# A change to a kernel

A Trainium2 kernel in Tile for eight cores. Each change is traced through the code before it is run; then its result is given, and at the end why.

## The inputs

From the reference program:

~~~python
kernel_name = 'mk_xattn_seq_d1_seqx_r2_51e4e8'
~~~

The reference program's inputs, by name, type and shape, before any split over the cores:

~~~text
x: bfloat16 [4, 2048, 640]
ctx_768: bfloat16 [4, 154, 384]
L0_xattn_Wq: bfloat16 [640, 640]
L0_xattn_Wk: bfloat16 [384, 640]
L0_xattn_Wv: bfloat16 [384, 640]
L0_xattn_Wq_ca: bfloat16 [4, 640]
L0_xattn_Wk_ca: bfloat16 [384, 640]
L0_xattn_Wv_ca: bfloat16 [384, 640]
L0_xattn_Wout: bfloat16 [640, 640]
L0_xattn_b_out: bfloat16 [640]
~~~

## The kernel

This version passes the check below.

~~~python
import ml_dtypes
import numpy as np
from concourse import mybir, bass
from concourse.libnrt import PhysicalAddress, get_dma_mask_from_physical, logical_to_physical_core_id
BATCH = ("core_a", "core_b")
F32 = mybir.dt.float32
BF = mybir.dt.bfloat16
ALU = mybir.AluOpType
AX = mybir.AxisListType
ACTF = mybir.ActivationFunctionType
H, NH, D, SK, CAD, S = 640, 8, 80, 150, 384, 2048
SC = float(1.0 / np.sqrt(80.0))
CQ = 193
PAIRS = [(j, h) for j in range(5) for h in range(NH) if max(128 * j, D * h) < min(128 * j + 128, D * h + D)]
JH = [[h for (jj, h) in PAIRS if jj == j] for j in range(5)]
JOFF = [PAIRS.index((j, JH[j][0])) for j in range(5)]
def input_shard_spec():
    return {"x": (BATCH, None, None), "ctx_768": (BATCH, None, None)}
def _consts():
    p = np.arange(128)
    m = np.zeros((128, 5, 8), np.float32)
    for j in range(5):
        for h in range(8):
            v = 128 * j + p - D * h
            m[:, j, h] = (v >= 0) & (v < D)
    mask2 = np.stack([((p // 4) % 8) == h for h in range(8)], 1).astype(np.float32)
    sel = np.zeros((128, 128), np.float32)
    for t in range(4):
        sel[t] = (p % 4) == t
    cb = np.concatenate([np.eye(128, dtype=np.float32), sel, m.reshape(128, 40), mask2], 1).astype(ml_dtypes.bfloat16)
    idx = np.linspace(0, CAD - 1, S).astype(np.int64)
    e = np.zeros((2, 98, 1024), np.float32)
    for half in range(2):
        for t in range(1024):
            w = t // 512
            c = idx[1024 * half + t] - 191 * half - 95 * w
            e[half, c, t] = 1.0
    return cb, e.astype(ml_dtypes.bfloat16)
def kernel(tc, ins, outs):
    nc = tc.nc
    out = outs[0]
    x, ctx = ins["x"], ins["ctx_768"]
    W = {k: ins["L0_xattn_" + k][:] if k == "b_out" else ins["L0_xattn_" + k][:, :] for k in ("Wq", "Wk", "Wv", "Wq_ca", "Wk_ca", "Wv_ca", "Wout", "b_out")}
    cb, e = _consts()
    grp = np.repeat(np.eye(32, dtype=np.float32), 4, axis=0)
    id_d = nc.inline_tensor(np.concatenate([np.eye(128, dtype=np.float32), grp], 1), name="const_i")
    cb_d = nc.inline_tensor(cb, name="const_b")
    e_d = nc.inline_tensor(e, name="const_e")
    pid = nc.sync.partition_id()
    half = nc.sync.snap(pid % 2)
    big = tc.sbuf_pool(name="big", bufs=1)
    work = tc.sbuf_pool(name="work", bufs=2)
    psA = tc.psum_pool(name="psA", bufs=2)
    psB = tc.psum_pool(name="psB", bufs=3)
    psU = tc.psum_pool(name="psU", bufs=1)
    with big as bp, work as wp, psA as pa, psB as pb, psU as pu:
        T = lambda shape, dt, name: bp.tile(shape, dt, name=name)
        NT = 8
        y = [T([128, H], BF, f"y{i}") for i in range(NT)]
        EN = mybir.EngineType
        early = tc.sbuf_pool(name="early", bufs=1)
        ep = early.__enter__()
        T2 = lambda shape, dt, name: ep.tile(shape, dt, name=name)
        ctx1 = T2([128, CAD], BF, "ctx1")
        ctx2 = T2([26, CAD], BF, "ctx2")
        can = T2([4, CAD], BF, "can")
        wqca = T2([4, H], BF, "wqca")
        cbt = T([128, cb.shape[1]], BF, "cbt")
        et = T([98, 1024], BF, "et")
        xT = T2([128, 5, 1024], BF, "xT")
        wq = T2([128, 5, H], BF, "wq")
        wqT = T2([128, 5, H], BF, "wqT")
        wk = T2([128, 3, 320], BF, "wk")
        wv = T2([128, 3, 320], BF, "wv")
        wkca = T2([128, 3, H], BF, "wkca")
        wvca = T2([128, 3, 320], BF, "wvca")
        wo = T([128, 5, H], BF, "wo")
        xb = T([128, NT, H], BF, "xb")
        bb = T([128, H], BF, "bb")
        wz = T2([128, 512], BF, "wz")
        mine, far = half * 320, 320 - half * 320
        def wload(t, w):
            nc.sync.dma_start(out=t[:], in_=w.rearrange("(k p) f -> p k f", p=128))
        def wcols(t, w, c0, n0=0):
            nc.sync.dma_start(out=t[:, :, n0:n0 + 320], in_=w[:, bass.ds(c0, 320)].rearrange("(k p) f -> p k f", p=128))
        tok0 = [half * 1024, half * 1024 + 512]
        def xtload(g):
            nc.sync.dma_start_transpose(out=xT[:, :, 512 * g:512 * g + 512], in_=x[0, bass.ds(tok0[g], 512), :])
        manual = tc.manual_schedule(engines={EN.PE, EN.Activation, EN.DVE, EN.Pool, EN.SP})
        manual.__enter__()
        idf_t = T([128, 160], F32, "idf")
        idf = idf_t[:, 0:128]
        nc.scalar.dma_start(out=cbt[:], in_=cb_d[:, :])
        nc.scalar.dma_start(out=wqca[:], in_=W["Wq_ca"])
        nc.scalar.dma_start(out=can[:], in_=ctx[0, 150:154, :])
        xtload(0)
        nc.scalar.dma_start(out=ctx1[:], in_=ctx[0, 0:128, :])
        nc.scalar.dma_start(out=ctx2[:], in_=ctx[0, 128:154, :])
        wcols(wq, W["Wq"], mine)
        wcols(wq, W["Wq"], far, 320)
        halfv = nc.vector.snap(nc.vector.partition_id() % 2)
        xtload(1)
        nc.sync.dma_start_transpose(out=wqT[:], in_=W["Wq"])
        wload(wkca, W["Wk_ca"])
        wcols(wk, W["Wk"], mine)
        wcols(wvca, W["Wv_ca"], mine)
        wcols(wv, W["Wv"], mine)
        nc.sync.dma_start(out=et[:], in_=e_d[bass.ds(half, 1), :, :].squeeze(0))
        nc.sync.dma_start(out=idf_t[:], in_=id_d[:, :])
        mask1 = cbt[:, 256:296].rearrange("p (j h) -> p j h", h=8)
        mask2 = cbt[:, 296:304]
        idb = cbt[:, 0:128]
        sel = cbt[0:4, 128:256]
        bank = lambda dt=F32, nm="pb": pb.tile([128, 512 if dt == F32 else 1024], dt, name="pb")
        nc.vector.memset(wz[:], 0.0)
        dummy = wp.tile([128, 1], F32, name="dummy")
        nc.scalar.activation(dummy[:], wz[:, 0:1], ACTF.Exp)
        encT = T2([128, 3, 288], BF, "encT")
        caT = T2([128, 3, 160], BF, "caT")
        xbt = T2([128, 16, 8, 32], BF, "xbt")
        vz = T([128, 10, 160], BF, "vz")
        pp = [T([128, 8, 160], BF, f"pp{i}") for i in range(2)]
        nc.gpsimd.memset(encT[:, :, 144:160], 0.0)
        nc.gpsimd.memset(caT[:], 0.0)
        nc.gpsimd.memset(xbt[:, 0:8], 0.0)
        nc.gpsimd.memset(xbt[:, 0:8, :, 24:25], 1.0)
        nc.gpsimd.memset(vz[:, 0:5], 0.0)
        for t in pp:
            nc.gpsimd.memset(t[:, :, 150:160], 0.0)
        ps = bank()
        for i in range(5):
            nc.tensor.matmul(ps[:], wz[:, 0:128], wz[:], start=True, stop=True)
        ps = bank(BF)
        for j in range(5):
            nc.tensor.transpose(ps[:, 4 * j:4 * j + 4], wqca[:, 128 * j:128 * j + 128], idb[0:4, 0:4])
        wbd = T2([128, 5, 8, 4], BF, "wbd")
        nc.vector.tensor_tensor(
            wbd[:], ps[:, 0:20].rearrange("p (j t) -> p j t", t=4).unsqueeze(2).to_broadcast([128, 5, 8, 4]),
            mask1.unsqueeze(3).to_broadcast([128, 5, 8, 4]), ALU.mult)
        ps = bank()
        nc.tensor.matmul(ps[:, 0:CAD], sel, can[:], start=True, stop=True)
        psca = ps
        cabd = T2([128, 8, CQ], BF, "cabd")
        def cabuild(h0, h1):
            nc.vector.tensor_tensor(
                cabd[:, h0:h1], psca[:, bass.ds(halfv * 191, CQ)].unsqueeze(1).to_broadcast([128, h1 - h0, CQ]),
                mask2[:, h0:h1].unsqueeze(2).to_broadcast([128, h1 - h0, CQ]), ALU.mult)
        cabd2 = cabd[:].rearrange("p h c -> p (h c)")
        mu = T([128, 1], F32, "mu")
        fence = T([128, 2], BF, "fence")
        kp = T([128, 4, 128], BF, "kp")
        kraw = T2([128, 2, 128], F32, "kraw")
        kfar = T2([128, 2, 128], F32, "kfar")
        qT = T([128, 5, 1024], BF, "qT")
        pca = {}
        def enctr():
            ps = bank(BF)
            ps3 = ps[:, 0:480].rearrange("p (k c) -> p k c", c=160)
            for k in range(3):
                nc.tensor.transpose(ps3[:, k, 0:128], ctx1[:, 128 * k:128 * k + 128], idb)
                nc.tensor.transpose(ps3[:, k, 128:154], ctx2[:, 128 * k:128 * k + 128], idb[0:26, 0:26])
            nc.vector.tensor_copy(encT[:, :, 0:150], ps3[:, :, 0:150])
            nc.vector.tensor_copy(caT[:, :, 150:154], ps3[:, :, 150:154])
            nc.vector.tensor_copy(encT[:, :, 160:288], encT[:, :, 0:128])
        def kprime(g):
            ps = bank()
            for k in range(5):
                for q in range(4):
                    nc.tensor.matmul(ps[32 * q:32 * q + 32, 0:128], wbd[:, k].rearrange("p h t -> p (h t)"),
                                     xT[:, k, 512 * g + 128 * q:512 * g + 128 * q + 128],
                                     start=(k == 0), stop=(k == 4), skip_group_check=True)
            if g == 0:
                for k in range(5):
                    for q in range(4):
                        nc.tensor.matmul(ps[32 * q:32 * q + 32, 128:129], wbd[:, k].rearrange("p h t -> p (h t)"),
                                         xT[:, k, 0:1], start=False, stop=(k == 4), skip_group_check=True)
                nc.vector.tensor_scalar(kp[:, g, :], ps[:, 0:128], ps[:, 128:129], SC, op0=ALU.subtract, op1=ALU.mult)
                nc.vector.tensor_copy(mu[:], ps[:, 128:129])
            else:
                nc.vector.tensor_scalar(kp[:, g, :], ps[:, 0:128], mu[:], SC, op0=ALU.subtract, op1=ALU.mult)
            nc.vector.tensor_copy(kraw[:, g, :], ps[:, 0:128])
        def kprime_far():
            nc.vector.tensor_scalar(kp[:, 2:4, :], kfar[:], mu[:], SC, op0=ALU.subtract, op1=ALU.mult)
        def quad(g, hp, mid=None):
            if hp == 0:
                pca[g] = ep.tile([128, 4, 8 * CQ], BF, name="pca", bufs=3)
            t = pca[g]
            ss = [pa.tile([128, 2, 512], F32, name="s") for _ in range(2)]
            for a in range(2):
                if a and mid:
                    mid()
                for q in range(2 * a, 2 * a + 2):
                    nc.tensor.matmul(ss[a][:, q % 2, 0:2 * CQ], kp[32 * q:32 * q + 32, g, :],
                                     cabd2[32 * q:32 * q + 32, 2 * CQ * hp:2 * CQ * hp + 2 * CQ], start=True, stop=True)
            for a in range(2):
                nc.scalar.activation(t[:, 2 * a:2 * a + 2, 2 * CQ * hp:2 * CQ * hp + 2 * CQ], ss[a][:, :, 0:2 * CQ], ACTF.Exp)
        held = {}
        def qproj(g, m, eng=None, k0=0, k1=5):
            if k0 == 0:
                held[g, m] = pu.tile([128, 512], F32, name="u") if (g, m) == (1, 2) else bank()
            ps = held[g, m]
            for k in range(k0, k1):
                nc.tensor.matmul(ps[:], wq[:, k, 128 * m:128 * m + 128], xT[:, k, 512 * g:512 * g + 512],
                                 start=(k == 0), stop=(k == 4))
            if k1 == 5 and eng != "later":
                qevac(g, m, eng)
        def qevac(g, m, eng=None):
            ps = held[g, m]
            if eng is None:
                nc.vector.tensor_copy(qT[:, m, 512 * g:512 * g + 512], ps[:])
            else:
                nc.scalar.copy(qT[:, m, 512 * g:512 * g + 512], ps[:])
        u = pu.tile([128, 512], F32, name="u")
        def xbproj(g):
            for a in range(2):
                ps = bank()
                p4 = ps[:].rearrange("p (t h x) -> p t h x", t=2, h=8)
                for t in range(2):
                    kt = 4 * g + 2 * a + t
                    for j in range(5):
                        n = len(JH[j])
                        nc.tensor.matmul(p4[:, t, JH[j][0]:JH[j][0] + n, 0:24], xT[:, j, 128 * kt:128 * kt + 128],
                                         bbk[:, JOFF[j]:JOFF[j] + n, :],
                                         start=(t == 0 and j == 0), stop=(j == 4), skip_group_check=True)
                nc.vector.tensor_copy(xbt[:, 4 * g + 2 * a:4 * g + 2 * a + 2, :, 0:24], p4[:, :, :, 0:24])
        def capv(g, h0=0, h1=8, q0=0, q1=4):
            for q in range(q0, q1):
                kt = 4 * g + q
                for h in range(h0, h1):
                    r = 32 * (h % 4)
                    nc.tensor.matmul(u[r:r + 32, CQ * (h // 4):CQ * (h // 4) + CQ], xbt[:, kt, h, :],
                                     pca[g][:, q, CQ * h:CQ * h + CQ],
                                     start=(kt == 0 and h < 4), stop=(kt == 15), skip_group_check=True)
        qd = tc.dram_tile([H, 512], BF, name="qd")
        qh = T([80, 8, 1024], BF, "qh")
        kh = T([80, 8, SK], BF, "kh")
        kT = T2([128, 3, SK], BF, "kT")
        def qmap():
            nc.sync.dma_start(out=qd[:, :].rearrange("(j p) t -> p j t", p=128), in_=qT[:, :, 0:512])
            nc.sync.dma_start(out=qh[:, :, 0:512], in_=qd[:, :].rearrange("(h d) t -> d h t", d=80))
        def remap(dst, src, j, heads):
            for h in heads:
                lo, hi = max(128 * j, D * h), min(128 * j + 128, D * h + D)
                nc.sync.dma_start(out=dst(h)[lo - D * h:hi - D * h], in_=src(j)[lo - 128 * j:hi - 128 * j])
        def qmap1(j):
            remap(lambda h: qh[:, h, 512:1024], lambda j: qT[:, j, 512:1024], j, JH[j])
        def kproj():
            ps = bank()
            for j in range(3):
                m = 128 if j < 2 else 64
                for k in range(3):
                    nc.tensor.matmul(ps[0:m, SK * j:SK * j + SK], wk[:, k, 128 * j:128 * j + m], encT[:, k, 0:SK],
                                     start=(j == 0 and k == 0), stop=(k == 2), skip_group_check=True)
            nc.vector.tensor_scalar_mul(kT[:, 0:2, :].rearrange("p j c -> p (j c)"), ps[:, 0:2 * SK], SC)
            nc.vector.tensor_scalar_mul(kT[0:64, 2, :], ps[0:64, 2 * SK:3 * SK], SC)
            for j in range(3):
                remap(lambda h: kh[:, h, :], lambda j: kT[:, j, :], j, [h for h in JH[j] if h < 4])
        k2 = T([128, 5, 4], F32, "k2")
        k2d = T([128, 5, 3], F32, "k2d")
        k2b = T([128, 5, 8, 3], BF, "k2b")
        bbk = T([128, 12, 24], BF, "bbk")
        def k2proj():
            ps = bank()
            pk = ps[:, 0:20].rearrange("p (j t) -> p j t", t=4)
            for j in range(5):
                for k in range(3):
                    nc.tensor.matmul(pk[:, j, :], wkca[:, k, 128 * j:128 * j + 128], caT[:, k, 150:154],
                                     start=(j == 0 and k == 0), stop=(k == 2), skip_group_check=True)
            nc.vector.tensor_scalar_mul(k2[:], pk, SC)
            nc.vector.tensor_tensor(k2d[:], k2[:, :, 0:3], k2[:, :, 3:4].to_broadcast([128, 5, 3]), ALU.subtract)
            nc.vector.tensor_tensor(k2b[:], k2d[:].unsqueeze(2).to_broadcast([128, 5, 8, 3]),
                                    mask1.unsqueeze(3).to_broadcast([128, 5, 8, 3]), ALU.mult)
        def bproj():
            ps = bank()
            pbm = ps[:, 0:120].rearrange("p (j x) -> p j x", x=24)
            for jo in range(5):
                for j in range(5):
                    nc.tensor.matmul(pbm[:, jo, :], wqT[:, j, 128 * jo:128 * jo + 128], k2b[:, j].rearrange("p h t -> p (h t)"),
                                     start=(jo == 0 and j == 0), stop=(j == 4), skip_group_check=True)
            for j in range(5):
                n = len(JH[j])
                nc.vector.tensor_tensor(
                    bbk[:, JOFF[j]:JOFF[j] + n, :], pbm[:, j, :].unsqueeze(1).to_broadcast([128, n, 24]),
                    mask1[:, j, JH[j][0]:JH[j][0] + n].unsqueeze(2).to_broadcast([128, n, 24]), ALU.mult)
        VC = [sorted({(128 * c) // 160, (128 * c + 127) // 160}) for c in range(10)]
        def vproj(cs, eng):
            ps = bank()
            off, cps = 0, []
            for c in cs:
                n = 80 * len(VC[c])
                st = (128 * c) % 160
                h0 = VC[c][0]
                for k in range(3):
                    nc.tensor.matmul(ps[:, off:off + n], encT[:, k, st:st + 128], wv[:, k, 80 * h0:80 * h0 + n],
                                     start=(c == cs[0] and k == 0), stop=(k == 2), skip_group_check=True)
                split = 160 - st if st else 128
                for i, h in enumerate(VC[c]):
                    lo, hi = (0, min(split, 128)) if i == 0 else (split, 128)
                    r = lo
                    while r < hi:
                        step = min(hi - r, {0: 128, 32: 32, 64: 64, 96: 32}[r])
                        cps.append((r, step, c, 80 * i, off + 80 * i))
                        r += step
                off += n
            for r, step, c, o, po in cps:
                if eng == "act":
                    nc.scalar.copy(vz[r:r + step, c, o:o + 80], ps[r:r + step, po:po + 80])
                else:
                    nc.vector.tensor_copy(vz[r:r + step, c, o:o + 80], ps[r:r + step, po:po + 80])
        v2 = T([128, 4, 80], BF, "v2")
        def v2proj():
            ps = bank()
            for k in range(3):
                nc.tensor.matmul(ps[:, 0:320], caT[:, k, 26:154], wvca[:, k, :], start=(k == 0), stop=(k == 2))
            nc.vector.tensor_copy(v2[96:128].rearrange("p h d -> p (h d)"), ps[96:128, 0:320])
        def v2place():
            for h in range(4):
                c, r = divmod(160 * h + 150, 128)
                nc.sync.dma_start(out=vz[r:r + 4, c, 0:80], in_=v2[124:128, h, :])
        def warm(n):
            ps = bank()
            for i in range(n):
                nc.tensor.matmul(ps[:], wz[:, 0:128], wz[:], start=True, stop=True)
        p2e = T([128, NT, 8, 4], F32, "p2e")
        s4 = T([98, 2, 8, 4], F32, "s4")
        nc.vector.memset(s4[:], 0.0)
        def expand(w):
            ps = bank()
            for i in range(4):
                nc.tensor.matmul(ps[:, 32 * i:32 * i + 32], et[:, 512 * w + 128 * i:512 * w + 128 * i + 128], p2[:, w, :],
                                 start=(i == 0), stop=True, skip_group_check=True)
            p3 = ps[:, 0:128].rearrange("p (i x) -> p i x", x=32)
            for a in range(2):
                o = halfv * 16 if a == 0 else 16 - halfv * 16
                nc.vector.tensor_copy(p2e[:, 4 * w:4 * w + 4, 4 * a:4 * a + 4, :].rearrange("p i h t -> p i (h t)"), p3[:, :, bass.ds(o, 16)])
        st = {}
        def score(i, a, now=True):
            tk = slice(128 * i, 128 * i + 128)
            if a == 0:
                st[i] = dict(nm=wp.tile([128, 8], F32, name="nm"), l=wp.tile([128, 8], F32, name="l"), rl=wp.tile([128, 8], F32, name="rl"),
                             PT=wp.tile([128, 10, 128], BF, name="PT"), O=wp.tile([128, 8, 80], BF, name="O"), OT=wp.tile([128, 5, 128], BF, name="OT"))
            nm, l = st[i]["nm"], st[i]["l"]
            if i == 0 and a == 0:
                s = [bank(), bank()]
            else:
                sp = pa.tile([128, 2, 512], F32, name="s")
                s = [sp[:, 0, :], sp[:, 1, :]]
                st[i][a, "pair"] = sp
            for k in range(4):
                nc.tensor.matmul(s[k // 2][:, SK * (k % 2):SK * (k % 2) + SK], qh[:, 4 * a + k, tk], kh[:, 4 * a + k, :],
                                 start=(k % 2 == 0), stop=(k % 2 == 1), skip_group_check=True)
            st[i][a] = s
            if now:
                rowmax(i, a)
        def rowmax(i, a, bs=(0, 1)):
            nm = st[i]["nm"]
            if (a, "pair") in st[i] and len(bs) == 2:
                nc.vector.tensor_reduce(nm[:, 4 * a:4 * a + 4], st[i][a, "pair"][:, :, 0:300].rearrange("p b (h k) -> p b h k", k=SK),
                                        AX.X, ALU.max, negate=True)
            else:
                for b in bs:
                    nc.vector.tensor_reduce(nm[:, 4 * a + 2 * b:4 * a + 2 * b + 2], st[i][a][b][:, 0:300].rearrange("p (h k) -> p h k", k=SK),
                                            AX.X, ALU.max, negate=True)
        def expo(i, a, k0=0, k1=4):
            P, nm, l, s = pp[i % 2], st[i]["nm"], st[i]["l"], st[i][a]
            for k in range(k0, k1):
                h = 4 * a + k
                nc.scalar.activation(P[:, h, 0:SK], s[k // 2][:, SK * (k % 2):SK * (k % 2) + SK], ACTF.Exp,
                                     bias=nm[:, h:h + 1], accum_out=l[:, h:h + 1])
        def pca_(i, a):
            P, l = pp[i % 2], st[i]["l"]
            hs = slice(4 * a, 4 * a + 4)
            nc.gpsimd.tensor_tensor(P[:, hs, 150:154], p2e[:, i, hs, :], l[:, hs].unsqueeze(2).to_broadcast([128, 4, 4]), ALU.mult)
        def xbadd(i):
            nc.gpsimd.tensor_tensor(xb[:, i, :], xb[:, i, :], bb[:], ALU.add)
        def ptr(i, a, part=None):
            PT = st[i]["PT"]
            Pf = pp[i % 2][:].rearrange("p h k -> p (h k)")
            if part != "copy":
                ps = st[i]["ptr"] = bank(BF)
                for c in range(5):
                    cc_ = 5 * a + c
                    nc.tensor.transpose(ps[:, 128 * c:128 * c + 128], Pf[:, 128 * cc_:128 * cc_ + 128], idb)
            ps = st[i]["ptr"]
            if part == "transpose":
                return
            if a:
                nc.vector.reciprocal(st[i]["rl"][:], st[i]["l"][:])
                nc.vector.tensor_copy(PT[:, 5:10, :].rearrange("p c t -> p (c t)"), ps[:, 0:640])
            else:
                nc.scalar.copy(PT[:, 0:5, :].rearrange("p c t -> p (c t)"), ps[:, 0:640])
        def pv(i, a):
            PT, O, rl, l = st[i]["PT"], st[i]["O"], st[i]["rl"], st[i]["l"]
            ps = bank()
            for c in range(5 * a, 5 * a + 5):
                n = 80 * len(VC[c])
                o = 80 * (VC[c][0] - 4 * a)
                nc.tensor.matmul(ps[:, o:o + n], PT[:, c, :], vz[:, c, 0:n], start=(c == 5 * a), stop=(c == 5 * a + 4), skip_group_check=True)
            nc.vector.tensor_tensor(O[:, 4 * a:4 * a + 4, :], ps[:, 0:320].rearrange("p (h d) -> p h d", d=80),
                                    rl[:, 4 * a:4 * a + 4].unsqueeze(2).to_broadcast([128, 4, 80]), ALU.mult)
        def otr(i):
            O, OT = st[i]["O"], st[i]["OT"]
            Of = O[:].rearrange("p h d -> p (h d)")
            ps, p2_ = bank(BF), pu.tile([128, 1024], BF, name="u")
            for j in range(5):
                o = p2_[:, 128 * (j - 3):128 * (j - 3) + 128] if j >= 3 else ps[:, 128 * j:128 * j + 128]
                nc.tensor.transpose(o, Of[:, 128 * j:128 * j + 128], idb)
            nc.vector.tensor_copy(OT[:, 0:3, :].rearrange("p c t -> p (c t)"), ps[:, 0:384])
            nc.scalar.copy(OT[:, 3:5, :].rearrange("p c t -> p (c t)"), p2_[:, 0:256])
        def wout(i, a):
            OT = st[i]["OT"]
            ps = pu.tile([128, 512], F32, name="u") if a else bank()
            for j in range(5):
                nc.tensor.matmul(ps[:, 0:320], OT[:, j, :], wo[:, j, 320 * a:320 * a + 320], start=(j == 0), stop=(j == 4))
            nc.vector.tensor_tensor(y[i][:, 320 * a:320 * a + 320], ps[:, 0:320], xb[:, i, 320 * a:320 * a + 320], ALU.add)
        LIMIT = 60.0
        camax = T2([128, 1], F32, "camax")
        kmax = T2([128, 1], F32, "kmax")
        okf = T2([1, 2], F32, "okf")
        oki = T2([1, 1], mybir.dt.int32, "oki")
        def guard():
            nc.vector.tensor_reduce(kmax[:], kp[:].rearrange("p g k -> p (g k)"), AX.X, ALU.max, apply_absolute_value=True)
            nc.vector.tensor_tensor(kmax[:], kmax[:], camax[:], ALU.mult)
        def guard2():
            ps = bank()
            nc.tensor.matmul(ps[0:1, 0:32], kmax[:], idf_t[:, 128:160], start=True, stop=True)
            nc.vector.tensor_reduce(okf[:, 0:1], ps[0:1, 0:32], AX.X, ALU.max)
            nc.vector.tensor_scalar(oki[:], okf[:, 0:1], LIMIT, None, op0=ALU.is_le)
        mx4 = T2([98, 4], F32, "mx4")
        mx1 = T2([98, 1], F32, "mx1")
        nmB = T2([98, 2, 128], BF, "nmB")
        pex = T2([128, CQ], BF, "pex")
        cah = T2([128, CQ], BF, "cah")
        kpg = T2([128, 128], BF, "kpg")
        xbh = T2([128, 4, 32], BF, "xbh")
        def exact(tp, sx):
            tph = tp[0:98, :].rearrange("p (w h x) -> p w h x", w=2, h=8)
            ps, acc = sx[:, 0, :], sx[:, 1, :]
            with tc.For_i(0, 8) as h:
                nc.vector.tensor_copy(cah[:], cabd[:, bass.ds(h, 1), :].squeeze(1))
                for w in range(2):
                    for q in range(4):
                        nc.tensor.matmul(ps[0:98, :], cah[32 * q:32 * q + 32, 95 * w:95 * w + 98],
                                         kp[32 * q:32 * q + 32].rearrange("p g k -> p (g k)"), start=True, stop=True)
                        nc.vector.tensor_reduce(mx4[:, q:q + 1], ps[0:98, :], AX.X, ALU.max)
                    nc.vector.tensor_reduce(mx1[:], mx4[:], AX.X, ALU.max, negate=True)
                    nc.vector.tensor_copy(nmB[:, w, :], mx1[:].to_broadcast([98, 128]))
                nc.tensor.matmul(acc[0:98, 0:64], wz[:, 0:98], wz[:, 0:64], start=True, stop=False, skip_group_check=True)
                with tc.For_i(0, 4) as g:
                    nc.vector.tensor_copy(kpg[:], kp[:, bass.ds(g, 1), :].squeeze(1))
                    nc.vector.tensor_copy(xbh[:], xbt[:, bass.ds(g * 4, 4), bass.ds(h, 1), :].squeeze(2))
                    for q in range(4):
                        nc.tensor.matmul(ps[:, 0:CQ], kpg[32 * q:32 * q + 32, :], cah[32 * q:32 * q + 32, :],
                                         start=True, stop=False, skip_group_check=True)
                        nc.tensor.matmul(ps[:, 0:98], nmB[:, 0, :], idb[0:98, 0:98], start=False, stop=False, skip_group_check=True)
                        nc.tensor.matmul(ps[:, 98:CQ], nmB[:, 1, :], idb[0:98, 3:98], start=False, stop=True, skip_group_check=True)
                        nc.scalar.activation(pex[:], ps[:, 0:CQ], ACTF.Exp)
                        for w in range(2):
                            nc.tensor.matmul(acc[0:98, 32 * w:32 * w + 32], pex[:, 95 * w:95 * w + 98], xbh[:, q, :],
                                             start=False, stop=False, skip_group_check=True)
                nc.vector.tensor_copy(tph[:, :, bass.ds(h, 1), :].squeeze(2), acc[0:98, 0:64].rearrange("p (w x) -> p w x", w=2))
        cabuild(0, 2)
        warm(2)
        kprime(0)
        warm(1)
        quad(0, 0)
        cabuild(2, 4)
        cabuild(4, 6)
        cabuild(6, 8)
        nc.vector.tensor_reduce(camax[:], psca[:, 0:CAD], AX.X, ALU.max, apply_absolute_value=True)
        enctr()
        qproj(0, 0, None, 0, 3)
        quad(0, 1)
        qproj(0, 0, None, 3, 5)
        qproj(0, 1, None, 0, 3)
        quad(0, 2)
        qproj(0, 1, None, 3, 5)
        qproj(0, 2, None, 0, 3)
        quad(0, 3)
        kprime(1)
        nc.gpsimd.tensor_copy(fence[:, 0:1], xT[:, 4, 1023:1024])
        nc.gpsimd.tensor_copy(fence[:, 1:2], wqT[:, 4, 639:640])
        with tc.collective(replica_groups=[list(range(8))], shared_outs=[kfar[:], xbt[:, 8:16], kh[:, 4:8, :], vz[:, 5:10, :]],
                           sems=4, stream="swap") as cx:
            def swap(dst, src, sem):
                for arm in tc.SwitchCoreId([EN.Pool], n=512):
                    rank = arm.logical % 8
                    tgt = logical_to_physical_core_id(arm.logical - rank + (rank ^ 1), arm.node_id_4, trn_type="TRN2")
                    pa_ = PhysicalAddress.from_phys(tgt)
                    cx.remote_dma(dst, src, remote_sem=sem, pid=pa_.pnc, routing_id=pa_.rid,
                                  dma_engine_mask=get_dma_mask_from_physical(arm.pa.phys, tgt))
            swap(kfar[:], kraw[:], cx.sems[0])
            cx.wait_inc(cx.sems[0], 16, acquire=[kfar[:]])
            qproj(0, 2, None, 3, 5)
            quad(1, 0, lambda: qproj(0, 3, None, 0, 2))
            qproj(0, 3, None, 2, 5)
            quad(1, 1)
            qproj(0, 4)
            qmap()
            quad(1, 2)
            k2proj()
            kproj()
            quad(1, 3)
            kprime_far()
            bproj()
            vproj((3, 4), "dve")
            quad(2, 0)
            xbproj(0)
            v2proj()
            quad(2, 1)
            xbproj(1)
            swap(kh[:, 4:8, :], kh[:, 0:4, :], cx.sems[2])
            swap(xbt[:, 8:16], xbt[:, 0:8], cx.sems[1])
            vproj((0, 1, 2), "dve")
            v2place()
            quad(2, 2)
            guard()
            capv(0)
            quad(2, 3, lambda: qproj(1, 0, None, 0, 2))
            swap(vz[:, 5:10, :], vz[:, 0:5, :], cx.sems[3])
            cx.wait_inc(cx.sems[1], 16, acquire=[xbt[:, 8:16]])
            cx.wait_inc(cx.sems[2], 16, acquire=[kh[:, 4:8, :]])
            cx.wait_inc(cx.sems[3], 16, acquire=[vz[:, 5:10, :]])
            qproj(1, 0, None, 2, 5)
            qmap1(0)
            nc.sync.dma_start(out=xb[:], in_=x[0, bass.ds(half * 1024, 1024), :].rearrange("(t p) f -> p t f", p=128))
            nc.sync.dma_start(out=bb[:], in_=W["b_out"].partition_broadcast(128))
            nc.sync.dma_start(out=wo[:, 0:2, :], in_=W["Wout"][bass.ds(mine, 256), :].rearrange("(k p) f -> p k f", p=128))
            nc.sync.dma_start(out=wo[0:64, 2, :], in_=W["Wout"][bass.ds(mine + 256, 64), :])
            nc.sync.dma_start(out=wo[64:128, 2, :], in_=W["Wout"][bass.ds(far, 64), :])
            nc.sync.dma_start(out=wo[:, 3:5, :], in_=W["Wout"][bass.ds(far + 64, 256), :].rearrange("(k p) f -> p k f", p=128))
            quad(3, 0)
            guard2()
            capv(1)
            quad(3, 1, lambda: qproj(1, 1, None, 0, 2))
            qproj(1, 1, None, 2, 3)
            ok = nc.values_load(oki[:], engines=[EN.PE, EN.Activation, EN.DVE, EN.Pool, EN.SP], skip_runtime_bounds_check_because="0/1 flag, only compared")
            quad(3, 2, lambda: qproj(1, 1, None, 3, 5))
            qmap1(1)
            capv(2, 0, 8, 0, 2)
            xbadd(0)
            xbadd(1)
            quad(3, 3, lambda: capv(2, 0, 8, 2, 4))
            score(0, 0)
            capv(3, 0, 4)
            capv(3, 4, 6)
        sx = pa.tile([128, 2, 512], F32, name="s")
        capv(3, 6, 8)
        us = T2([128, 2, 2, 98], F32, "us")
        rl2 = T([98, 2, 8], F32, "rl2")
        prod = T2([98, 2, 8, 24], F32, "prod")
        m2 = T([98, 2, 8], F32, "m2")
        e4 = T([98, 2, 8, 4], F32, "e4")
        l2 = T([98, 2, 8], F32, "l2")
        p2 = T([98, 2, 32], BF, "p2")
        tp = pu.tile([128, 512], F32, name="u")
        tv = tp[0:98, :].rearrange("p (w h x) -> p w h x", w=2, h=8)
        def s_rl(w):
            nc.vector.reciprocal(rl2[:, w], tv[:, w, :, 24])
        def s_prod(w):
            nc.vector.tensor_tensor(prod[:, w], tv[:, w, :, 0:24], rl2[:, w].unsqueeze(2).to_broadcast([98, 8, 24]), ALU.mult)
        def s_sum(w):
            nc.vector.tensor_reduce(s4[:, w, :, 0:3], prod[:, w].rearrange("p h (y t) -> p y t h", t=3), AX.X, ALU.add)
        def s_max(w):
            nc.vector.tensor_reduce(m2[:, w], s4[:, w], AX.X, ALU.max)
        def s_sub(w):
            nc.vector.tensor_tensor(e4[:, w], s4[:, w], m2[:, w].unsqueeze(2).to_broadcast([98, 8, 4]), ALU.subtract)
        def s_exp(w):
            nc.scalar.activation(e4[:, w], e4[:, w], ACTF.Exp)
        def s_l(w):
            nc.vector.tensor_reduce(l2[:, w], e4[:, w], AX.X, ALU.add)
        def s_rec(w):
            nc.vector.reciprocal(l2[:, w], l2[:, w])
        def s_p2(w):
            nc.vector.tensor_tensor(p2[:, w].rearrange("p (h t) -> p h t", t=4), e4[:, w], l2[:, w].unsqueeze(2).to_broadcast([98, 8, 4]), ALU.mult)
        uw = u[:, 0:2 * CQ].rearrange("p (a c) -> p a c", a=2)
        expo(0, 0, 0, 2)
        for w in range(2):
            nc.vector.tensor_copy(us[:, w], uw[:, :, 95 * w:95 * w + 98])
        expo(0, 0, 2, 4)
        score(0, 1)
        qproj(1, 4, "later", 0, 2)
        for w in range(2):
            for a in range(2):
                nc.tensor.transpose(tp[0:98, 256 * w + 128 * a:256 * w + 128 * a + 128], us[:, w, a, :], idf)
        with tc.If(ok >= 1, preferred_fallthrough_block=False) as safe:
            pass
        with safe.Else():
            exact(tp, sx)
        s_rl(0)
        s_rl(1)
        s_prod(0)
        s_prod(1)
        s_sum(0)
        s_max(0)
        s_sub(0)
        qproj(1, 4, "later", 2, 5)
        score(1, 0, False)
        qproj(1, 3, "later")
        expo(0, 1, 0, 3)
        qevac(1, 4, "act")
        qmap1(4)
        s_exp(0)
        rowmax(1, 0)
        expo(0, 1, 3, 4)
        expo(1, 0, 0, 2)
        s_l(0)
        s_rec(0)
        s_p2(0)
        s_sum(1)
        qproj(1, 2, "later", 0, 1)
        expand(0)
        score(1, 1)
        s_max(1)
        s_sub(1)
        qevac(1, 3, "act")
        qmap1(3)
        pca_(0, 0)
        pca_(0, 1)
        qproj(1, 2, "later", 1, 3)
        expo(1, 0, 2, 4)
        s_exp(1)
        ptr(0, 0)
        ptr(0, 1)
        qproj(1, 2, "later", 3, 5)
        s_l(1)
        s_rec(1)
        s_p2(1)
        pca_(1, 0)
        expo(1, 1)
        pca_(1, 1)
        pv(0, 0)
        pv(0, 1)
        qevac(1, 2)
        qmap1(2)
        expand(1)
        early.__exit__(None, None, None)
        late = tc.sbuf_pool(name="late", bufs=1)
        lp = late.__enter__()
        evA = [lp.tile([128, 3, H], BF, name=f"evA{i}") for i in range(NT)]
        evB = [lp.tile([128, 4, H], BF, name=f"evB{i}") for i in range(NT)]
        ov = out.rearrange("b (h t p) f -> p t (b h) f", h=2, p=128)
        with tc.collective(replica_groups=[list(range(8))], shared_outs=[t[:] for t in evA + evB], sems=2 * NT) as cc:
            def send(i, c0, c1, sA, sB):
                for arm in tc.SwitchCoreId([EN.Pool], n=512):
                    rank = arm.logical % 8
                    tgt = logical_to_physical_core_id(arm.logical - rank, arm.node_id_4, trn_type="TRN2")
                    pa_ = PhysicalAddress.from_phys(tgt)
                    if rank == 0:
                        if i == 0:
                            cc.wait_entry_barrier(synchronizes=[t[:] for t in evA + evB])
                        cc.wait_inc(sA, 3 * 16, acquire=[evA[i][:, :, c0:c1]])
                        cc.wait_inc(sB, 4 * 8, acquire=[evB[i][:, :, c0:c1]])
                    else:
                        dst = evA[i][:, rank - 1, c0:c1] if rank < 4 else evB[i][:, rank - 4, c0:c1]
                        cc.remote_dma(dst, y[i][:, c0:c1], remote_sem=sA if rank < 4 else sB, pid=pa_.pnc, routing_id=pa_.rid,
                                      dma_engine_mask=get_dma_mask_from_physical(arm.pa.phys, tgt))
                nc.sync.dma_start(out=ov[:, i, 0, c0:c1], in_=y[i][:, c0:c1], cond=(pid == 0))
                nc.sync.dma_start(out=ov[:, i, 1:4, c0:c1], in_=evA[i][:, :, c0:c1], cond=(pid == 0))
                nc.sync.dma_start(out=ov[:, i, 4:8, c0:c1], in_=evB[i][:, :, c0:c1], cond=(pid == 0))
            for i in range(1, NT + 1):
                n = i + 1 < NT
                if n:
                    score(i + 1, 0)
                if i < NT:
                    ptr(i, 0)
                otr(i - 1)
                if i < NT:
                    ptr(i, 1)
                if n:
                    expo(i + 1, 0)
                    pca_(i + 1, 0)
                    score(i + 1, 1)
                    expo(i + 1, 1)
                    pca_(i + 1, 1)
                    xbadd(i + 1)
                if i < NT:
                    pv(i, 0)
                wout(i - 1, 0)
                if i < NT:
                    pv(i, 1)
                wout(i - 1, 1)
                send(i - 1, 0, 640, cc.sems[2 * i - 2], cc.sems[2 * i - 1])
        manual.__exit__(None, None, None)
        late.__exit__(None, None, None)
~~~

## The check

Each version is built for the chip and then run in the instruction-level simulator with its race detector on. The run must end, and the outputs must be finite and agree with the reference within bounds. A version can fail by a data race, a semaphore race, a deadlock, NaN or inf, wrong values, a read of memory that it has not written, or a refusal by the build. The simulator fills memory that was never written with NaN and refuses most reads of bytes that still belong to an earlier tile. Tile gives a tile its slot at its first write; tiles of one tag take their slots in the order in which the code first writes them, while other ready work may be reordered; a deadlock over slots is found when the kernel is built.

## Change 1, to the kernel above

~~~diff
--- before.py
+++ after.py
@@ -115,16 +115,15 @@
         nc.vector.memset(wz[:], 0.0)
         dummy = wp.tile([128, 1], F32, name="dummy")
         nc.scalar.activation(dummy[:], wz[:, 0:1], ACTF.Exp)
-        encT = T2([128, 3, 288], BF, "encT")
+        encT = T2([128, 3, 160], BF, "encT")
         caT = T2([128, 3, 160], BF, "caT")
         xbt = T2([128, 16, 8, 32], BF, "xbt")
-        vz = T([128, 10, 160], BF, "vz")
+        vz = T([128, 10, 80], BF, "vz")
         pp = [T([128, 8, 160], BF, f"pp{i}") for i in range(2)]
         nc.gpsimd.memset(encT[:, :, 144:160], 0.0)
         nc.gpsimd.memset(caT[:], 0.0)
         nc.gpsimd.memset(xbt[:, 0:8], 0.0)
         nc.gpsimd.memset(xbt[:, 0:8, :, 24:25], 1.0)
-        nc.gpsimd.memset(vz[:, 0:5], 0.0)
         for t in pp:
             nc.gpsimd.memset(t[:, :, 150:160], 0.0)
         ps = bank()
@@ -161,7 +160,6 @@
                 nc.tensor.transpose(ps3[:, k, 128:154], ctx2[:, 128 * k:128 * k + 128], idb[0:26, 0:26])
             nc.vector.tensor_copy(encT[:, :, 0:150], ps3[:, :, 0:150])
             nc.vector.tensor_copy(caT[:, :, 150:154], ps3[:, :, 150:154])
-            nc.vector.tensor_copy(encT[:, :, 160:288], encT[:, :, 0:128])
         def kprime(g):
             ps = bank()
             for k in range(5):
@@ -282,31 +280,15 @@
                 nc.vector.tensor_tensor(
                     bbk[:, JOFF[j]:JOFF[j] + n, :], pbm[:, j, :].unsqueeze(1).to_broadcast([128, n, 24]),
                     mask1[:, j, JH[j][0]:JH[j][0] + n].unsqueeze(2).to_broadcast([128, n, 24]), ALU.mult)
-        VC = [sorted({(128 * c) // 160, (128 * c + 127) // 160}) for c in range(10)]
-        def vproj(cs, eng):
-            ps = bank()
-            off, cps = 0, []
-            for c in cs:
-                n = 80 * len(VC[c])
-                st = (128 * c) % 160
-                h0 = VC[c][0]
-                for k in range(3):
-                    nc.tensor.matmul(ps[:, off:off + n], encT[:, k, st:st + 128], wv[:, k, 80 * h0:80 * h0 + n],
-                                     start=(c == cs[0] and k == 0), stop=(k == 2), skip_group_check=True)
-                split = 160 - st if st else 128
-                for i, h in enumerate(VC[c]):
-                    lo, hi = (0, min(split, 128)) if i == 0 else (split, 128)
-                    r = lo
-                    while r < hi:
-                        step = min(hi - r, {0: 128, 32: 32, 64: 64, 96: 32}[r])
-                        cps.append((r, step, c, 80 * i, off + 80 * i))
-                        r += step
-                off += n
-            for r, step, c, o, po in cps:
-                if eng == "act":
-                    nc.scalar.copy(vz[r:r + step, c, o:o + 80], ps[r:r + step, po:po + 80])
-                else:
-                    nc.vector.tensor_copy(vz[r:r + step, c, o:o + 80], ps[r:r + step, po:po + 80])
+        def vproj():
+            ps = bank()
+            for k in range(3):
+                nc.tensor.matmul(ps[:, 0:320], encT[:, k, 0:128], wv[:, k, :], start=(k == 0), stop=(k == 2), skip_group_check=True)
+            for k in range(3):
+                for h in range(4):
+                    nc.tensor.matmul(ps[32 * h:32 * h + 32, 320:400], encT[:, k, 128:160], wv[:, k, 80 * h:80 * h + 80],
+                                     start=False, stop=(k == 2), skip_group_check=True)
+            nc.vector.tensor_copy(vz[:, 0:5, :].rearrange("p c d -> p (c d)"), ps[:, 0:400])
         v2 = T([128, 4, 80], BF, "v2")
         def v2proj():
             ps = bank()
@@ -315,8 +297,7 @@
             nc.vector.tensor_copy(v2[96:128].rearrange("p h d -> p (h d)"), ps[96:128, 0:320])
         def v2place():
             for h in range(4):
-                c, r = divmod(160 * h + 150, 128)
-                nc.sync.dma_start(out=vz[r:r + 4, c, 0:80], in_=v2[124:128, h, :])
+                nc.sync.dma_start(out=vz[32 * h + 22:32 * h + 26, 4, :], in_=v2[124:128, h, :])
         def warm(n):
             ps = bank()
             for i in range(n):
@@ -375,12 +356,15 @@
             nc.gpsimd.tensor_tensor(xb[:, i, :], xb[:, i, :], bb[:], ALU.add)
         def ptr(i, a, part=None):
             PT = st[i]["PT"]
-            Pf = pp[i % 2][:].rearrange("p h k -> p (h k)")
+            P = pp[i % 2]
             if part != "copy":
                 ps = st[i]["ptr"] = bank(BF)
                 for c in range(5):
-                    cc_ = 5 * a + c
-                    nc.tensor.transpose(ps[:, 128 * c:128 * c + 128], Pf[:, 128 * cc_:128 * cc_ + 128], idb)
+                    if c < 4:
+                        nc.tensor.transpose(ps[:, 128 * c:128 * c + 128], P[:, 4 * a + c, 0:128], idb)
+                    else:
+                        for h in range(4):
+                            nc.tensor.transpose(ps[32 * h:32 * h + 32, 512:640], P[:, 4 * a + h, 128:160], idb)
             ps = st[i]["ptr"]
             if part == "transpose":
                 return
@@ -390,14 +374,22 @@
             else:
                 nc.scalar.copy(PT[:, 0:5, :].rearrange("p c t -> p (c t)"), ps[:, 0:640])
         def pv(i, a):
-            PT, O, rl, l = st[i]["PT"], st[i]["O"], st[i]["rl"], st[i]["l"]
-            ps = bank()
-            for c in range(5 * a, 5 * a + 5):
-                n = 80 * len(VC[c])
-                o = 80 * (VC[c][0] - 4 * a)
-                nc.tensor.matmul(ps[:, o:o + n], PT[:, c, :], vz[:, c, 0:n], start=(c == 5 * a), stop=(c == 5 * a + 4), skip_group_check=True)
-            nc.vector.tensor_tensor(O[:, 4 * a:4 * a + 4, :], ps[:, 0:320].rearrange("p (h d) -> p h d", d=80),
-                                    rl[:, 4 * a:4 * a + 4].unsqueeze(2).to_broadcast([128, 4, 80]), ALU.mult)
+            PT, O, rl = st[i]["PT"], st[i]["O"], st[i]["rl"]
+            if a == 0:
+                st[i]["eo"] = [bank(), bank()]
+            eo = st[i]["eo"]
+            for p in range(2):
+                o = slice(80 * (2 * a + p), 80 * (2 * a + p) + 80)
+                for b in range(2):
+                    r = slice(32 * (2 * p + b), 32 * (2 * p + b) + 32)
+                    nc.tensor.matmul(eo[b][:, o], PT[r, 5 * a + 4, :], vz[r, 5 * a + 4, :], start=(a == 0 and p == 0), stop=False, skip_group_check=True)
+                for b in range(2):
+                    c = 5 * a + 2 * p + b
+                    nc.tensor.matmul(eo[b][:, o], PT[:, c, :], vz[:, c, :], start=False, stop=(a == 1 and p == 1), skip_group_check=True)
+            if a:
+                for b in range(2):
+                    nc.vector.tensor_tensor(O[:].rearrange("p (x b) d -> p b x d", b=2)[:, b], eo[b][:, 0:320].rearrange("p (h d) -> p h d", d=80),
+                                            rl[:].rearrange("p (x b) -> p b x", b=2)[:, b].unsqueeze(2).to_broadcast([128, 4, 80]), ALU.mult)
         def otr(i):
             O, OT = st[i]["O"], st[i]["OT"]
             Of = O[:].rearrange("p h d -> p (h d)")
@@ -409,7 +401,7 @@
             nc.scalar.copy(OT[:, 3:5, :].rearrange("p c t -> p (c t)"), p2_[:, 0:256])
         def wout(i, a):
             OT = st[i]["OT"]
-            ps = pu.tile([128, 512], F32, name="u") if a else bank()
+            ps = bank() if a else pu.tile([128, 512], F32, name="u")
             for j in range(5):
                 nc.tensor.matmul(ps[:, 0:320], OT[:, j, :], wo[:, j, 320 * a:320 * a + 320], start=(j == 0), stop=(j == 4))
             nc.vector.tensor_tensor(y[i][:, 320 * a:320 * a + 320], ps[:, 0:320], xb[:, i, 320 * a:320 * a + 320], ALU.add)
@@ -503,7 +495,6 @@
             quad(1, 3)
             kprime_far()
             bproj()
-            vproj((3, 4), "dve")
             quad(2, 0)
             xbproj(0)
             v2proj()
@@ -511,7 +502,7 @@
             xbproj(1)
             swap(kh[:, 4:8, :], kh[:, 0:4, :], cx.sems[2])
             swap(xbt[:, 8:16], xbt[:, 0:8], cx.sems[1])
-            vproj((0, 1, 2), "dve")
+            vproj()
             v2place()
             quad(2, 2)
             guard()
~~~

### Trace

1. Hunks in order.
 - `encT` shrinks to 160 columns; `vz` shrinks to `[128, 10, 80]`; the Pool memset of `vz[:, 0:5]` goes.
 - `enctr` loses the copy into `encT[:, :, 160:288]`.
 - `vproj` becomes one bank: 320 columns for keys 0..127 and 80 columns of 32-row blocks for keys 128..159, then one DVE copy.
 - `v2place` targets `vz[32h+22:32h+26, 4, :]`.
 - `ptr` makes four full transposes and four 32-row transposes per half.
 - `pv` holds two "pb" banks `eo` over both halves, uses K=32 and K=128 matmuls, and evacuates at `a == 1`.
 - `wout` swaps pools: half 0 takes "u", half 1 takes "pb".
 - The call `vproj((3, 4), "dve")` goes; `vproj((0, 1, 2), "dve")` becomes `vproj()`.

2. `encT`. Remaining readers are `kproj` (`encT[:, k, 0:SK]`, 0..149) and `vproj` (0:128, 128:160). The memset writes 144:160 and the DVE copy writes 0:150, in that program order with an overlap that Tile orders. Columns 150..159 are therefore zero and all 160 are written. No reader of 160:288 remains.

3. `vproj` PSUM. For k=0, `ps[:, 0:320]` has `start=True`, which clears the bits of the whole bank in all four quadrants; k=1,2 add. Next, k=0, h=0..3 write `ps[32h:32h+32, 320:400]` with `start=False`. Does that add to stale data? The Trainium skill (PSUM) says a matmul without first_mm overwrites where the bit is clear. Columns 320:400 were cleared and not written since, so k=0 overwrites and k=1,2 add. Each h owns one whole quadrant, so the per-quadrant bit setting does not reach another h. Width is 400 × 4 = 1600 bytes, inside 2 KiB. Operands: K=128 on both sides, M=32, output start 0/32/64/96, all legal column tiles.

4. Is the whole of `vz[:, 0:5]` written without the memset? The copy moves `ps[:, 0:400]` to 5 × 80 = 400 elements on 128 partitions. Columns 0:320 are written on all rows, and 320:400 by the four blocks. Chunk h (0..3) is head h keys 0..127; chunk 4 row 32h+r is head h key 128+r, and rows r=22..31 are zero from `encT`. Every byte has a writer.

5. `v2place`. `v2` row 124 comes from `caT` column 26+124 = 150, so rows 124..127 are keys 150..153. Key 150 is row 32h+22 of chunk 4. For h=3 this is rows 118..121, in bounds. Source and target are both `[4, 80]`. `v2proj()` is called before `vproj()`, and `v2place()` after it, so the DMA overwrite follows the copy as a tracked WAW dependency.

6. `vz` slot. Formerly the memset came before the collective; now `shared_outs` names `vz[:, 5:10, :]` before any local write. Could a peer write into an unassigned tile? `kh` is in the same position: its first local writes are the `remap` DMAs in `kproj`, inside the collective, and `kfar` has no local write at all, yet both are in that list. `vz` belongs to "big" with a name of its own and bufs=1, so no other tile shares the slot. The swap sends 5 × 80 elements to an equal shape, `cx.sems[3]` still waits for 16, and `acquire=[vz[:, 5:10, :]]` covers the later reads. No remaining local instruction writes 5:10.

7. `ptr`. For c=0..3, `P[:, 4a+c, 0:128]` goes to `ps[:, 128c:128c+128]`. For c=4, each h has in `[128, 32]`, identity `[128, 128]`, out `[32, 128]` at partitions 32h, columns 512:640. `out = in.T @ identity` gives K=128, M=32, N=128, so shapes agree and the output dtype is BF as the input. A 2-byte transpose always overwrites and has even unit-step runs here. After four h, all 128 rows of 512:640 are filled, so the 640-column evacuation reads only written bytes. The source columns 128:160 are written by `expo` (to 149), by `pca_` (150:154) and by the memset (154:160 zero). PT chunk 5a+4 row 32h+r is then head 4a+h key 128+r, matching `vz` chunk 5a+4.

8. `pv` head mapping. a=0,p=0,b=0: row block 0:32, chunk 0, columns 0:80 of `eo[0]`, head 0. a=0,p=1,b=1: rows 96:128, chunk 3, columns 80:160 of `eo[1]`, head 3. a=1,p=1,b=1: chunk 8, columns 240:320 of `eo[1]`, head 7. In general slot x=2a+p of bank b is head 2x+b. The evacuation views `O` and `rl` as `(x b)` with b=2, so slot x of b is head 2x+b. The two agree. Output, PSUM input and broadcast `rl` are each `[128, 4, 80]`.

9. `pv` bits. Only the first matmul into each `eo[b]` has `start=True`; it is K=32 but M=128, so all quadrants are cleared. Later column slots overwrite on first touch, and the K=128 matmul adds. Columns 0:320 are all written when a=1 ends.

10. Can row tiles collide in a bank? The Trainium skill (PSUM) warns that different row tiles writing one bank × quadrant collide. The order is rows 0→`eo[0]`, rows 32→`eo[1]`, full→`eo[0]`, full→`eo[1]`, rows 64→`eo[0]`, rows 96→`eo[1]`, full, full. Adjacent row tiles hit different banks. Between the row 0 and row 64 writes to `eo[0]` stand two full-array matmuls that need every row group, so those two cannot be running side by side. A full matmul after a row tile into one bank reuses that tile's row group, and the skill states that MATMULs start and complete in program order. Across halves, a=0 also ends with full matmuls. This closes, with some residue: the skill does not give the exact case of a row tile followed by a full tile.

11. Slots of "pb" (3) at the prologue. Allocation order: the two `score(0, 0)` banks, `qproj(1, 4)`, `qproj(1, 3)`, `expand(0)`, `ptr(0, 0)`, `ptr(0, 1)`, `eo[0]`, `eo[1]`, `expand(1)`. Before `pv(0, 0)`, `qevac(1, 4)`, `qevac(1, 3)`, the `expand(0)` copies and both `ptr` evacuations have been issued on ACT or DVE, none waiting for `pv`. Two slots come free for `eo`, and `expand(1)` takes the third or an `eo` slot after its DVE product. No other bank is requested between the two halves of `pv(0)`.

12. Slots in the loop, i=1. "pb": ptr(1,0), otr(0), ptr(1,1), eo0, eo1, wout(0,1). The evacuations of the first three precede `pv(1, 0)` on ACT and DVE. Between the halves only `wout(0, 0)` allocates, and it takes "u", which `otr(0)`'s ACT copy released. wout(0,1) can take the third slot. Next trip, ptr(2,0) needs one `eo` slot or wout's: the DVE products and add are issued by then. i=4 repeats this. i=8 has only otr(7) and wout(7,1) on "pb", and otr then wout(7,0) on "u". No cycle.

13. DVE order: `wout(i-1, 0)`'s add stands before the `pv(i, 1)` products, and PE issues `wout(i-1, 0)` before `pv(i, 1)`, so the queues agree. `rl` is written in `ptr(i, 1)`, before both products. `O` is first written in `pv(i, 1)`, in i order, and read by `otr(i)` on the next trip. DVE reads `eo[b]` only after that bank's last matmul, a dependency Tile tracks.

14. Leftover names: `VC` was used only in the old `vproj` and `pv`; `Pf` only in `ptr`. Both are gone with their uses. SBUF only shrinks.

15. Weighing. No fault was found. The riskiest new access is the K=32 matmul into `eo[b]` beside other row tiles; it is closed by the alternation `eo[b][:, o]` with the full matmuls between pairs. The two banks held over `pv` are the next risk, closed by `ps = bank() if a else pu.tile(...)`. The forecast is that the run ends with matching values.

Verdict before the run: it passes the check (chance of passing: 85 in 100).

### Result

The version failed with a data race.

~~~text
concourse.bass_interp.WorkerRaceCondition: Worker process crashed during simulation: 1 (exit code 1), 2 (exit code 1), 3 (exit code 1), 4 (exit code 1), 5 (exit code 1), 6 (exit code 1), 7 (exit code 1), 8 (exit code 1)
Worker 1 raised bass_rust.PsumBankConflict: PSUM bank conflict (core 0): PE WRITE(pb_3069) and the earlier PE WRITE(pb_3069) both use PSUM bank 4, partitions 0-31, and nothing orders them: the earlier instruction is PE instruction #937 and engine PE is only synchronized with PE instructions through #931. PSUM collision: two Tensor Engine matmuls from different row tiles (stationary operands at SBUF partitions 0 and 64, tiling mode 32x128) write the same PSUM bank quadrant (partitions 0-127 and 0-127) without ordering. The PE array runs different row tiles of one tiling mode concurrently; on tr [cut]
Prior Instruction I-3071 :  PE Matmult wait:S[DMAHW0_88]>=64 out=[dt.float32@pb_3069_set:[[512, 128], [1, 80]]] in=[dt.bfloat16@vz_166_set+320:[[800, 32], [1, 80]], dt.bfloat16@PT_2822_set+512:[[1280, 32], [1, 128]]] start_tensor_calc=True stop_tensor_calc=False tile_size=(32, 128) tile_position=(0, 0) ldweights=False  layer=timed_kernel
Current Instruction I-3075 :  PE Matmult wait:S[DMAHW2_88]>=64 out=[dt.float32@pb_3069_set+80:[[512, 128], [1, 80]]] in=[dt.bfloat16@vz_166_set+51520:[[800, 32], [1, 80]], dt.bfloat16@PT_2822_set+82432:[[1280, 32], [1, 128]]] start_tensor_calc=False stop_tensor_calc=False tile_size=(32, 128) tile_position=(64, 0) ldweights=False  layer=timed_kernel
Prior Instruction Traceback:
File "kernel.py", line 623, in kernel
pv(0, 0)
File "kernel.py", line 385, in pv
nc.tensor.matmul(eo[b][:, o], PT[r, 5 * a + 4, :], vz[r, 5 * a + 4, :], start=(a == 0 and p == 0), stop=False, skip_group_check=True)
~~~

## Trying a fix

Step 10 inspected this hazard and wrongly closed it. The earlier write, I-3071 (PE #937), is the tail matmul of `pv(0, 0)` for `p=0, b=0`: rows 0:32 into columns 0:80 of `eo[0]`. The current write, I-3075, is `p=1, b=0`: rows 64:96 into columns 80:160 of the same bank. PE is synchronized with itself only through #931, so the two full matmuls between them order nothing for different row tiles. The text after "on tr" is cut. The added K=32 line set it off; rows 32 and 96 repeat it in `eo[1]`, and both pairs recur at `a=1`. A repair needs one bank per row group or no row tiles. Four row groups exceed the three "pb" slots, so each tail becomes a K=128 product against a V tail zero outside its head's 32 rows. This keeps the aligned chunks, `ptr` and both `eo` banks.

~~~diff
--- before.py
+++ after.py
@@ -119,5 +119,6 @@
         caT = T2([128, 3, 160], BF, "caT")
         xbt = T2([128, 16, 8, 32], BF, "xbt")
-        vz = T([128, 10, 80], BF, "vz")
+        vz = T([128, 16, 80], BF, "vz")
+        nc.gpsimd.memset(vz[:, 4:8], 0.0)
         pp = [T([128, 8, 160], BF, f"pp{i}") for i in range(2)]
         nc.gpsimd.memset(encT[:, :, 144:160], 0.0)
@@ -289,5 +290,7 @@
                     nc.tensor.matmul(ps[32 * h:32 * h + 32, 320:400], encT[:, k, 128:160], wv[:, k, 80 * h:80 * h + 80],
                                      start=False, stop=(k == 2), skip_group_check=True)
-            nc.vector.tensor_copy(vz[:, 0:5, :].rearrange("p c d -> p (c d)"), ps[:, 0:400])
+            nc.vector.tensor_copy(vz[:, 0:4, :].rearrange("p c d -> p (c d)"), ps[:, 0:320])
+            for h in range(4):
+                nc.vector.tensor_copy(vz[32 * h:32 * h + 32, 4 + h, :], ps[32 * h:32 * h + 32, 320:400])
         v2 = T([128, 4, 80], BF, "v2")
         def v2proj():
@@ -298,5 +301,5 @@
         def v2place():
             for h in range(4):
-                nc.sync.dma_start(out=vz[32 * h + 22:32 * h + 26, 4, :], in_=v2[124:128, h, :])
+                nc.sync.dma_start(out=vz[32 * h + 22:32 * h + 26, 4 + h, :], in_=v2[124:128, h, :])
         def warm(n):
             ps = bank()
@@ -382,9 +385,8 @@
                 o = slice(80 * (2 * a + p), 80 * (2 * a + p) + 80)
                 for b in range(2):
-                    r = slice(32 * (2 * p + b), 32 * (2 * p + b) + 32)
-                    nc.tensor.matmul(eo[b][:, o], PT[r, 5 * a + 4, :], vz[r, 5 * a + 4, :], start=(a == 0 and p == 0), stop=False, skip_group_check=True)
+                    nc.tensor.matmul(eo[b][:, o], PT[:, 5 * a + 4, :], vz[:, 8 * a + 4 + 2 * p + b, :], start=(a == 0 and p == 0), stop=False, skip_group_check=True)
                 for b in range(2):
-                    c = 5 * a + 2 * p + b
-                    nc.tensor.matmul(eo[b][:, o], PT[:, c, :], vz[:, c, :], start=False, stop=(a == 1 and p == 1), skip_group_check=True)
+                    c = 2 * p + b
+                    nc.tensor.matmul(eo[b][:, o], PT[:, 5 * a + c, :], vz[:, 8 * a + c, :], start=False, stop=(a == 1 and p == 1), skip_group_check=True)
             if a:
                 for b in range(2):
@@ -473,5 +475,5 @@
         nc.gpsimd.tensor_copy(fence[:, 0:1], xT[:, 4, 1023:1024])
         nc.gpsimd.tensor_copy(fence[:, 1:2], wqT[:, 4, 639:640])
-        with tc.collective(replica_groups=[list(range(8))], shared_outs=[kfar[:], xbt[:, 8:16], kh[:, 4:8, :], vz[:, 5:10, :]],
+        with tc.collective(replica_groups=[list(range(8))], shared_outs=[kfar[:], xbt[:, 8:16], kh[:, 4:8, :], vz[:, 8:16, :]],
                            sems=4, stream="swap") as cx:
             def swap(dst, src, sem):
@@ -509,8 +511,8 @@
             capv(0)
             quad(2, 3, lambda: qproj(1, 0, None, 0, 2))
-            swap(vz[:, 5:10, :], vz[:, 0:5, :], cx.sems[3])
+            swap(vz[:, 8:16, :], vz[:, 0:8, :], cx.sems[3])
             cx.wait_inc(cx.sems[1], 16, acquire=[xbt[:, 8:16]])
             cx.wait_inc(cx.sems[2], 16, acquire=[kh[:, 4:8, :]])
-            cx.wait_inc(cx.sems[3], 16, acquire=[vz[:, 5:10, :]])
+            cx.wait_inc(cx.sems[3], 16, acquire=[vz[:, 8:16, :]])
             qproj(1, 0, None, 2, 5)
             qmap1(0)
~~~

Every matmul of `pv` now spans 128 rows, so no two row tiles meet in an `eo` bank. `vz` takes 16 × 80 × 2 = 2560 bytes per partition, under the original 3200. The memset, the five copies and `v2place` write all of `vz[:, 0:8]` before the swap. Slots are unchanged. The remaining risk is a fault later in the loop that this message hid, or an index slip between chunks 5a and 8a; both look small. Chance of passing: 86 in 100.

The patched version passed the check.

The run bears out that the row tiles in `pv` were the fault; the patched version was not run on a chip. The patch cures it, giving up the K=32 tails and a smaller swap: 8 × 80 elements per partition against 5 × 80. It adds a memset and replaces one copy with five. "A repair needs one bank per row group or no row tiles" is too narrow: a wait between the two writes would also order them. No other place needs mending.

## Why change 1 failed

The deciding rule is in the message and in the Trainium skill (PSUM): different row tiles of one tiling mode may not write one bank × quadrant at once, disjoint columns included, and software must order them. Queue order, also through full-array matmuls, adds no wait. Before the change every matmul of `pv` took `PT[:, c, :]` on all 128 rows, so no row tiles existed there.

The measured collisions between row tiles of one tiling mode gave error 1004 or wrong sums. Whether intervening full-array matmuls would keep this pair apart on a chip is not settled.

The trace in hindsight. Step 10 went wrong. It asked the right question and listed the right sequence, "rows 0→`eo[0]`" and later "rows 64→`eo[0]`". It then closed because "two full-array matmuls that need every row group" stood between, and took that, with program-order start and completion of MATMULs, as ordering. But Tile gives two TensorE instructions queue order only, which is not enough across row tiles. Step 10 also noted its residue as a row tile followed by a full tile, while the reported pair is two row tiles.

Step 15 repeated the closure. Steps 8 and 9, on head mapping and bits, hold. So do the slot counts in steps 11 and 12: the patched version requests the same banks in the same order, and it ran to the end.

To carry over. When a change introduces matmuls with K below 128, list for each PSUM bank the start partitions of the stationary operands that write it, and treat two different row tiles of one tiling mode in one bank quadrant as a conflict, even with full-array matmuls queued between them, unless a wait or an explicit drain orders them.
